# A change to a kernel

A Trainium2 kernel in raw Bass. Each change is traced through the code before it is run; then its result is given, and at the end why.

## The inputs

From the reference program:

~~~python
kernel_name = 'mk_gnn_preln_d4_gnn_r32_c21d67'
~~~

The reference program's inputs, by name, type and shape:

~~~text
x: float32 [3125, 64]
src: int32 [100000]
dst: int32 [100000]
edge_type_200: int32 [100000]
edge_type_8: int32 [100000]
edge_weight: float32 [100000]
L0_gnn_W: float32 [64, 64]
L1_gnn_W_node: float32 [64, 64]
L1_gnn_W_rel: float32 [64, 64]
L1_gnn_attvec: float32 [1, 192]
L1_gnn_rel_emb: float32 [200, 64]
L2_gnn_W: float32 [8, 64, 64]
L3_gnn_Wrel1: float32 [64, 32]
L3_gnn_brel1: float32 [32]
L3_gnn_Wroot1: float32 [64, 32]
L3_gnn_Wrel2: float32 [32, 64]
L3_gnn_brel2: float32 [64]
L3_gnn_Wroot2: float32 [32, 64]
L3_gnn_Wrel3: float32 [64, 64]
L3_gnn_brel3: float32 [64]
L3_gnn_Wroot3: float32 [64, 64]
L3_gnn_Wf1: float32 [129, 32]
L3_gnn_bf1: float32 [32]
L3_gnn_Wr1: float32 [32, 1]
L3_gnn_br1: float32 [1]
L3_gnn_Wf2: float32 [65, 32]
L3_gnn_bf2: float32 [32]
L3_gnn_Wr2: float32 [32, 1]
L3_gnn_br2: float32 [1]
~~~

## The kernel

This version passes the check below. Parts that the changes do not touch are left out, as marked.

~~~python
from contextlib import ExitStack
import concourse.bass as bass
from concourse import mybir
ALU = mybir.AluOpType
ACT = mybir.ActivationFunctionType
AX = mybir.AxisListType
F32 = mybir.dt.float32
F16 = mybir.dt.float16
BF16 = mybir.dt.bfloat16
I32 = mybir.dt.int32
U32 = mybir.dt.uint32
P = 128
N_NODES = 3125
N_EDGES = 100000
D = 64
N_REL = 200
N_TYPE = 8
H1 = 32
EH = 32
CH = -(-N_NODES // P)
NCH = CH + CH % 2
NP_ = NCH * P
FULL = N_NODES // P
TAIL = N_NODES - FULL * P
EP = 125
EC = N_EDGES // EP
RG = 8
NB = CH * CH
G = 4
MAX_TILES = (N_EDGES + (P - 1) * NB) // P
U = 4
TURNS = -(-MAX_TILES // (U * G))
GROUPS = U * TURNS
TILES = (GROUPS + 1) * G
TROWS = -(-TILES // P)
PADS = 192
REC = 8
TW = 288
TD = 200
GW = 256
AW = 72
BANK = 512
APB = BANK // AW
NEG = -1.0e30
EPS = 1e-5
assert EP * EC == N_EDGES and EC % RG == 0 and GROUPS % 2 == 0 and EP <= P
def build(nc, i, out):
    with ExitStack() as ctx:
        program(nc, ctx, i, out)
def program(nc, ctx, i, out):
    names = iter(range(10**6))
    def sb(name, shape, dt, at=ctx):
        return at.enter_context(nc.sbuf_tensor(f"{name}_{next(names)}", shape, dt))
    def sem(name):
        return ctx.enter_context(nc.semaphore(f"{name}_{next(names)}"))
    past = sem("past")
    rec = nc.dram_tensor("rec", [P * TILES, REC], F32, kind="Internal").ap()
    rows = nc.dram_tensor("rows", [3, TILES, P], F16, kind="Internal").ap()
    offs_d = nc.dram_tensor("offs_d", [5 * TROWS, P], I32, kind="Internal").ap()
    xw = nc.dram_tensor("xw", [N_TYPE * NP_, D], F32, kind="Internal").ap()
    acc = ctx.enter_context(nc.psum_tensor("acc", [P, 4 * BANK], F32))
    work = ctx.enter_context(nc.psum_tensor("work", [P, 4 * BANK], F32))
# ... lines 63 to 65 left out
    ident = sb("ident", [P, P], F32)
    zeros = sb("zeros", [P, BANK], BF16)
    src_lo = sb("src_lo", [P, TILES], F32)
    dst_lo = sb("dst_lo", [P, TILES], F32)
    weight = sb("weight", [P, TILES], F32)
    typed_src = sb("typed_src", [P, TILES], U32)
    offs = sb("offs", [1, 5, TROWS * P], I32)
    OFF_GS, OFF_GD, OFF_AD, OFF_AS, OFF_RS = range(5)
    xs = sb("xs", [P, NCH, D], F32)
    hs = sb("hs", [P, NCH, D], F32)
    xt = sb("xt", [P, 2, 2, P], F32)
    deg = sb("deg", [P, NCH], F32)
    def bank_chunks(b):
        lo, hi = b * APB, min((b + 1) * APB, NCH)
        n = hi - lo
        return lo, hi, acc[:, b * BANK:b * BANK + n * AW].rearrange("p (c w) -> p c w", w=AW)
    with ExitStack() as edges:
        bucket = sb("bucket", [EP, EC], F32, edges)
        record = sb("record", [EP, EC, REC], F32, edges)
        iota_b = sb("iota_b", [P, NB], F16, edges)
        onehot = sb("onehot", [EP, RG, NB], BF16, edges)
        ones = sb("ones", [P, P], BF16, edges)
        before = sb("before", [P, P], BF16, edges)
        notbefore = sb("notbefore", [P, P], BF16, edges)
        h_made = [sem(f"h_made{s}") for s in range(2)]
        h_used = [sem(f"h_used{s}") for s in range(2)]
        r_made, r_ready, r_read, r_step = sem("r_made"), sem("r_ready"), sem("r_read"), sem("r_step")
        r_staged, r_sent, r_free = sem("r_staged"), sem("r_sent"), sem("r_free")
        s_in, s_const, s_prep, s_pad, s_x = sem("s_in"), sem("s_const"), sem("s_prep"), sem("s_pad"), sem("s_x")
        with ExitStack() as tmp, nc.Block() as block:
            raw = sb("raw", [EP, 5, EC], I32, tmp)
            part = sb("part", [EP, 4, EC], I32, tmp)
            padrow = sb("padrow", [P, PADS, REC], F32, tmp)
            @block.sync
            def _(sp):
                for n, name in enumerate(("src", "dst", "edge_type_200", "edge_type_8")):
                    sp.dma_start(raw[:, n, :], i[name].rearrange("(p c) -> p c", p=EP)).then_inc(s_in, 16)
                sp.dma_start(raw[:, 4, :].bitcast(F32), i["edge_weight"].rearrange("(p c) -> p c", p=EP)).then_inc(s_in, 16)
                sp.wait_ge(s_const, 3)
                sp.dma_start(xs[:, 0:FULL, :], i["x"][0:FULL * P, :].rearrange("(c p) d -> p c d", p=P)).then_inc(s_x, 16)
                sp.dma_start(xs[0:TAIL, FULL, :], i["x"][FULL * P:N_NODES, :]).then_inc(s_x, 16)
                sp.wait_ge(s_const, 5)
                rec_rows = rec.rearrange("(p t) r -> p (t r)", p=P)
                for a in range(0, TILES, PADS):
                    n = min(PADS, TILES - a)
                    sp.dma_start(rec_rows[:, a * REC:(a + n) * REC],
                                 padrow[:, 0:n, :].rearrange("p t r -> p (t r)")).then_inc(s_pad, 16)
                sp.wait_ge(s_pad, 16 * -(-TILES // PADS))
                sp.wait_ge(s_x, 32)
            @block.gpsimd
            def _(gp):
                for m in h_used + [r_read, r_free]:
                    gp.sem_inc(m, 1)
                gp.memset(record[:, :, 5:REC], 0.0)
                gp.memset(ones[:, :], 1.0).then_inc(s_const, 1)
                gp.memset(zeros[:, :], 0.0).then_inc(s_const, 1)
                gp.memset(xs[:, :, :], 0.0).then_inc(s_const, 1)
                gp.memset(padrow[:, :, :], 0.0).then_inc(s_const, 1)
                gp.wait_ge(s_const, 4)
                gp.memset(padrow[:, :, 0:3], -1.0).then_inc(s_const, 1)
                gp.iota(iota_n[:, :], pattern=[[1, P]], base=0, channel_multiplier=0, allow_small_or_imprecise_dtypes=True)
                gp.iota(lane[:, :], pattern=[[0, 1]], base=0, channel_multiplier=1, allow_small_or_imprecise_dtypes=True)
                gp.iota(lane_hi[:, :], pattern=[[0, 1]], base=P, channel_multiplier=1, allow_small_or_imprecise_dtypes=True)
                gp.iota(iota_b[:, :], pattern=[[1, NB]], base=0, channel_multiplier=0, allow_small_or_imprecise_dtypes=True)
                gp.memset(onehot[:, :, :], 0.0).then_inc(s_const, 1)
            @block.vector
            def _(ve):
                n = 0
                ve.wait_ge(s_in, 16 * 5)
                for j in range(2):
                    ve.tensor_scalar(part[:, j, :], raw[:, j, :], P - 1, None, ALU.bitwise_and).then_inc(s_prep, 1)
                    ve.tensor_scalar(part[:, 2 + j, :], raw[:, j, :], 7, None, ALU.arith_shift_right).then_inc(s_prep, 1)
                ve.wait_ge(s_prep, 4)
                for j in range(2):
                    ve.tensor_copy(record[:, :, j], part[:, j, :])
                ve.tensor_copy(record[:, :, 2], raw[:, 2, :])
                ve.tensor_copy(record[:, :, 3], raw[:, 4, :].bitcast(F32))
                ve.scalar_tensor_tensor(out=record[:, :, 4], in0=raw[:, 3, :], scalar=float(NP_), in1=raw[:, 0, :],
                                        op0=ALU.mult, op1=ALU.add)
                ve.scalar_tensor_tensor(out=bucket[:, :], in0=part[:, 2, :], scalar=float(CH), in1=part[:, 3, :],
                                        op0=ALU.mult, op1=ALU.add)
                ve.wait_ge(s_const, 6)
                ve.tensor_scalar(ident[:, :], iota_n[:, :], lane[:, 0:1], None, ALU.is_equal)
                ve.tensor_scalar(before[:, :], iota_n[:, :], lane[:, 0:1], None, ALU.is_gt)
                ve.tensor_scalar(notbefore[:, :], iota_n[:, :], lane[:, 0:1], None, ALU.is_le)
                ve.memset(hs[:, :, :], 0.0)
                ve.memset(xt[:, :, :, :], 0.0)
        with nc.Block() as block:
            @block.vector
            def _(ve):
                with ve.Fori(0, EC // 2) as t:
                    for s in range(2):
                        ve.wait_ge(h_used[s], t + 1)
                        ve.tensor_scalar(onehot[:, s, :], iota_b[0:EP, :], bucket[:, bass.ds(2 * t + s, 1)], None,
                                         ALU.is_equal).then_inc(h_made[s], 1)
            @block.tensor
            def _(pe):
                for b in range(2):
                    pe.matmul(work[:, b * BANK:(b + 1) * BANK], zeros[:, 0:P], zeros[:, :], start=True, stop=True)
                with pe.Fori(0, EC // 2) as t:
                    for s in range(2):
                        pe.wait_ge(h_made[s], t + 1)
                        pe.matmul(work[:, 0:BANK], ones[0:EP, :], onehot[:, s, 0:BANK], start=False, stop=False, skip_group_check=True)
                        pe.matmul(work[:, BANK:NB], ones[0:EP, :], onehot[:, s, BANK:NB], start=False, stop=False,
                                  skip_group_check=True).then_inc(h_used[s], 1)
        with ExitStack() as tmp:
            base_hi = sb("base_hi", [1, NB], BF16, edges)
            base_lo = sb("base_lo", [1, NB], BF16, edges)
            ni = sb("ni", [P, NB], I32, tmp)
            nt = sb("nt", [P, NB], F32, tmp)
            one_f = sb("one_f", [P, NB], F32, tmp)
            ends = sb("ends", [P, NB], F32, tmp)
            starts = sb("starts", [P, NB], I32, tmp)
            st_a = sb("st_a", [1, NB], I32, tmp)
            less = sb("less", [P, NB], F32, tmp)
            tile_no = sb("tile_no", [P, TROWS], F32, tmp)
            tb = sb("tb", [P, TROWS], F32, tmp)
            steps = sb("steps", [P, CH - 1], F32, tmp)
            ge = sb("ge", [P, TROWS, CH - 1], F32, tmp)
            tcs = sb("tcs", [P, 2, TROWS], F32, tmp)
            tbank = sb("tbank", [P, 2, TROWS], F32, tmp)
            fld = sb("fld", [P, 5, TROWS], F32, tmp)
            fld_t = sb("fld_t", [5 * TROWS, P], I32, tmp)
            s_i, s_v, s_t, s_c, s_o = sem("s_i"), sem("s_v"), sem("s_t"), sem("s_c"), sem("s_o")
            with nc.Block() as block:
                @block.gpsimd
                def _(gp):
                    gp.iota(tile_no[:, :], pattern=[[P, TROWS]], base=0, channel_multiplier=1, allow_small_or_imprecise_dtypes=True)
                    gp.iota(steps[:, :], pattern=[[1, CH - 1]], base=1, channel_multiplier=0, allow_small_or_imprecise_dtypes=True)
                    gp.memset(one_f[:, :], 1.0).then_inc(s_i, 1)
                @block.vector
                def _(ve):
                    n = 0
                    def step(op):
                        nonlocal n
                        op.then_inc(s_v, 1)
                        n += 1
                        ve.wait_ge(s_v, n)
                    ve.wait_ge(s_i, 1)
                    step(ve.tensor_scalar(ni[:, :], work[:, 0:NB], float(P - 1), None, ALU.add))
                    step(ve.tensor_scalar(starts[:, :], ni[:, :], 7, None, ALU.arith_shift_right))
                    step(ve.tensor_copy(nt[:, :], starts[:, :]))
                    step(ve.tensor_tensor_scan(ends[:, :], one_f[:, :], nt[:, :], 0.0, ALU.mult, ALU.add))
                    step(ve.tensor_tensor(starts[:, :], ends[:, :], nt[:, :], ALU.subtract))
                    step(ve.tensor_scalar(st_a[:, :], starts[0:1, :], 31, None, ALU.bitwise_and))
                    step(ve.tensor_scalar(base_lo[:, :], st_a[:, :], float(P), None, ALU.mult))
                    step(ve.tensor_scalar(st_a[:, :], starts[0:1, :], 5, None, ALU.arith_shift_right))
                    step(ve.tensor_scalar(base_hi[:, :], st_a[:, :], float(32 * P), None, ALU.mult))
                    for k in range(TROWS):
                        step(ve.tensor_scalar(less[:, :], ends[:, :], tile_no[:, k:k + 1], None, ALU.is_le))
                        step(ve.tensor_reduce(tb[:, k:k + 1], less[:, :], AX.X, ALU.add))
                    step(ve.tensor_scalar(tb[:, :], tb[:, :], float(NB - 1), None, ALU.min))
                    step(ve.tensor_scalar(less[:, 0:CH - 1], steps[:, :], float(CH), None, ALU.mult))
                    step(ve.tensor_tensor(ge[:, :, :], tb[:, :].unsqueeze(2).to_broadcast([P, TROWS, CH - 1]),
                                          less[:, 0:CH - 1].unsqueeze(1).to_broadcast([P, TROWS, CH - 1]), ALU.is_ge))
                    step(ve.tensor_reduce(tcs[:, 0, :], ge[:, :, :], AX.X, ALU.add))
                    step(ve.scalar_tensor_tensor(out=tcs[:, 1, :], in0=tcs[:, 0, :], scalar=-float(CH), in1=tb[:, :],
                                                 op0=ALU.mult, op1=ALU.add))
                    nb = CH // APB
                    step(ve.tensor_scalar(less[:, 0:nb], steps[:, 0:nb], float(APB), None, ALU.mult))
                    for j in range(2):
                        step(ve.tensor_tensor(ge[:, :, 0:nb], tcs[:, j, :].unsqueeze(2).to_broadcast([P, TROWS, nb]),
                                              less[:, 0:nb].unsqueeze(1).to_broadcast([P, TROWS, nb]), ALU.is_ge))
                        step(ve.tensor_reduce(tbank[:, j, :], ge[:, :, 0:nb], AX.X, ALU.add))
                    step(ve.tensor_scalar(tbank[:, :, :], tbank[:, :, :], float(BANK - APB * AW), None, ALU.mult))
                    for j, f, w in ((0, OFF_GS, TW), (1, OFF_GD, TD)):
                        step(ve.tensor_scalar(fld[:, f, :], tcs[:, j, :], float(w), None, ALU.mult))
                    step(ve.tensor_scalar(fld[:, OFF_RS, :], tcs[:, 0, :], float(P), None, ALU.mult))
                    for j, f in ((0, OFF_AS), (1, OFF_AD)):
                        step(ve.scalar_tensor_tensor(out=fld[:, f, :], in0=tcs[:, j, :], scalar=float(AW), in1=tbank[:, j, :],
                                                     op0=ALU.mult, op1=ALU.add))
                    ve.sem_inc(s_t, 1)
                    ve.wait_ge(s_t, 2)
                    ve.tensor_copy(fld_t[:, :], work[0:5 * TROWS, 3 * BANK:3 * BANK + P]).then_inc(s_c, 1)
                @block.tensor
                def _(pe):
                    pe.wait_ge(s_t, 1)
                    pe.transpose(work[0:5 * TROWS, 3 * BANK:3 * BANK + P], fld[:, :, :].rearrange("p f t -> p (f t)"),
                                 ident[:, :]).then_inc(s_t, 1)
                @block.sync
                def _(sp):
                    sp.wait_ge(s_c, 1)
                    sp.dma_start(offs_d, fld_t[:, :]).then_inc(s_o, 16)
                    sp.wait_ge(s_o, 16)
                    sp.dma_start(offs[:, :, :], offs_d.rearrange("(o f t) p -> o f (t p)", o=1, f=5)).then_inc(s_o, 16)
                    sp.wait_ge(s_o, 32)
        with ExitStack() as tmp:
            junk = sb("junk", [EP, NB], BF16, tmp)
            place = sb("place", [EP, RG], F32, tmp)
            place_i = sb("place_i", [EP, RG], I32, tmp)
            place_lane = sb("place_lane", [EP, RG], I32, tmp)
            place_tile = sb("place_tile", [EP, RG], I32, tmp)
            address = sb("address", [EP, RG], U32, tmp)
            staged = sb("staged", [EP, RG, REC], F32, tmp)
            with nc.Block() as block:
                @block.vector
                def _(ve):
                    with ve.Fori(0, EC // RG) as t:
                        def mark(k):
                            ve.tensor_scalar(onehot[:, k, :], iota_b[0:EP, :], bucket[:, bass.ds(RG * t + k, 1)], None,
                                             ALU.is_equal).then_inc(r_made, 1)
                        mark(0)
                        for k in range(RG):
                            if k + 1 < RG:
                                mark(k + 1)
                            ve.wait_ge(r_ready, RG * t + k + 1)
                            if k == 0:
                                ve.wait_ge(r_made, RG * t + 1)
                            ve.tensor_tensor_reduce(junk[:, :], onehot[:, k, :], work[0:EP, 0:NB], 1.0, 0.0, ALU.mult,
                                                    ALU.add, place[:, k:k + 1]).then_inc(r_read, 1)
                            ve.wait_ge(r_made, RG * t + min(k + 2, RG))
                        ve.wait_ge(r_read, RG * t + RG + 1)
                        ve.tensor_copy(place_i[:, :], place[:, :]).then_inc(r_step, 1)
                        ve.wait_ge(r_step, 3 * t + 1)
                        ve.tensor_scalar(place_lane[:, :], place_i[:, :], P - 1, None, ALU.bitwise_and).then_inc(r_step, 1)
                        ve.tensor_scalar(place_tile[:, :], place_i[:, :], 7, None, ALU.arith_shift_right).then_inc(r_step, 1)
                        ve.wait_ge(r_step, 3 * t + 3)
                        ve.wait_ge(r_free, t + 1)
                        ve.scalar_tensor_tensor(out=address[:, :], in0=place_lane[:, :], scalar=float(TILES), in1=place_tile[:, :],
                                                op0=ALU.mult, op1=ALU.add)
                        ve.tensor_copy(staged[:, :, :], record[:, bass.ds(RG * t, RG), :]).then_inc(r_staged, 1)
                @block.tensor
                def _(pe):
                    def add(which, k):
                        pe.matmul(work[:, 0:BANK], which, onehot[:, k, 0:BANK], start=False, stop=False, skip_group_check=True)
                        return pe.matmul(work[:, BANK:NB], which, onehot[:, k, BANK:NB], start=False, stop=False, skip_group_check=True)
                    for b in range(2):
                        lo, hi = b * BANK, min((b + 1) * BANK, NB)
                        pe.matmul(work[:, b * BANK:(b + 1) * BANK], zeros[:, 0:P], zeros[:, :], start=True, stop=True)
                        for part in (base_hi, base_lo):
                            pe.matmul(work[:, lo:hi], ones[0:1, :], part[0:1, lo:hi], start=False, stop=False, skip_group_check=True)
                    with pe.Fori(0, EC // RG) as t:
                        for k in range(RG):
                            pe.wait_ge(r_read, RG * t + k + 1)
                            add(notbefore[0:EP, :], (k - 1) % RG)
                            pe.wait_ge(r_made, RG * t + k + 1)
                            add(before[0:EP, :], k).then_inc(r_ready, 1)
                @block.gpsimd
                def _(gp):
                    with gp.Fori(0, EC // RG) as t:
                        gp.wait_ge(r_staged, t + 1)
                        gp.sem_inc(past, 1)
                        for k in range(RG):
                            gp.indirect_dma_start(out=rec, out_offset=bass.IndirectOffsetOnAxis(ap=address[:, k:k + 1], axis=0),
                                                  in_=staged[:, k, :], in_offset=None).then_inc(r_sent, 16)
                        gp.wait_ge(r_sent, 16 * RG * t + 16 * RG)
                        gp.sem_inc(r_free, 1)
    with ExitStack() as tmp:
        allrec = sb("allrec", [P, TILES, REC], F32, tmp)
        row_sb = sb("row_sb", [P, 2, 3 * P], F16, tmp)
        s_l, s_u, s_w = sem("s_l"), sem("s_u"), sem("s_w")
        s_tp = [sem(f"s_tp{s}") for s in range(2)]
        s_cp = [sem(f"s_cp{s}") for s in range(2)]
        s_wr = [sem(f"s_wr{s}") for s in range(2)]
        spans = [(a, min(a + P, TILES)) for a in range(0, TILES, P)]
        with nc.Block() as block:
            @block.sync
            def _(sp):
                sp.dma_start(allrec[:, :, :], rec.rearrange("(p t) r -> p t r", p=P)).then_inc(s_l, 16)
                for n, (a, b) in enumerate(spans):
                    sp.wait_ge(s_cp[n % 2], n // 2 + 1)
                    sp.dma_start(rows[:, a:b, :].rearrange("f t e -> t f e"),
                                 row_sb[0:b - a, n % 2, :].rearrange("t (f e) -> t f e", f=3)).then_inc(s_wr[n % 2], 16)
                for s in range(2):
                    sp.wait_ge(s_wr[s], 16 * ((len(spans) + 1 - s) // 2))
            @block.tensor
            def _(pe):
                pe.wait_ge(s_l, 16)
                for n, (a, b) in enumerate(spans):
                    pe.wait_ge(s_cp[n % 2], n // 2)
                    for f in range(3):
                        mm = pe.transpose(work[0:b - a, (n % 2) * BANK + f * P:(n % 2) * BANK + (f + 1) * P],
                                          allrec[:, a:b, f], ident[:, :])
                    mm.then_inc(s_tp[n % 2], 1)
            @block.scalar
            def _(ac):
                for n, (a, b) in enumerate(spans):
                    ac.wait_ge(s_tp[n % 2], n // 2 + 1)
                    if n >= 2:
                        ac.wait_ge(s_wr[n % 2], 16 * (n // 2))
                    ac.copy(row_sb[0:b - a, n % 2, :], work[0:b - a, (n % 2) * BANK:(n % 2) * BANK + 3 * P]).then_inc(s_cp[n % 2], 1)
            @block.vector
            def _(ve):
                ve.wait_ge(s_l, 16)
                ve.tensor_copy(src_lo[:, :], allrec[:, :, 0])
                ve.tensor_copy(dst_lo[:, :], allrec[:, :, 1])
                ve.tensor_copy(weight[:, :], allrec[:, :, 3])
                ve.tensor_copy(typed_src[:, :], allrec[:, :, 4])
# ... lines 354 to 381 left out
    ACC_MAX = (CH - 1) * AW + (CH - 1) // APB * (BANK - APB * AW)
# ... lines 383 to 391 left out
        for what in ("marked", "gathered", "msg", "picked", "added", "part", "near", "kept", "sum"))
# ... lines 393 to 397 left out
    def edge_pass(name, fields, into, width, gathers, kind, share=None, mlp=None):
# ... lines 399 to 404 left out
            def _(gp):
                if counted["pass"]:
                    for m in pass_sems:
                        gp.sem_clear(m)
                for m in first_ones:
                    gp.sem_inc(m, 1)
            if kind == "maximum":
                @block.vector
                def _(ve):
                    ve.memset(cat[:, :, :], NEG)
                    ve.memset(cat2[:, :, :], NEG)
        counted["pass"] += 1
        with nc.Block() as block:
# ... lines 418 to 432 left out
            def _(ve):
                def mark(u, s, t, k):
                    ve.wait_ge(m_loaded[u], 16 * len(need_rows) * (t + 1))
                    ve.wait_ge(m_gathered[s], k + 1)
                    for n, (f, high) in enumerate(fields):
                        op = ve.tensor_scalar(marks[:, s, n, :], bcast[:, u, f, :], (lane_hi if high else lane)[:, 0:1], None,
                                              ALU.is_equal)
                    op.then_inc(m_marked[s], 1)
# ... lines 441 to 454 left out
                def message(g, s, k):
# ... lines 456 to 458 left out
                    if kind == "weighted":
# ... lines 460 to 474 left out
                        ve.scalar_tensor_tensor(out=hid, in0=hid, scalar=0.0, in1=w_out.unsqueeze(1).to_broadcast([P, G, EH]),
                                                op0=ALU.max, op1=ALU.mult).then_inc(m_step, 1)
                        ve.wait_ge(m_step, n0 + 2)
                        ve.tensor_reduce(small[:, s, 0, :], hid, AX.X, ALU.add).then_inc(m_step, 1)
                        ve.wait_ge(m_step, n0 + 3)
                        ve.tensor_scalar(dest[:, bass.ds(G * g, G)], small[:, s, 0, :], b_out, None, ALU.add).then_inc(m_step, 1)
                        ve.sem_inc(m_kept[s], 1)
                    elif kind == "maximum":
# ... lines 483 to 486 left out
                        ve.scalar_tensor_tensor(out=small[:, s, 0, :], in0=small[:, s, 1, :], scalar=0.2,
                                                in1=small[:, s, 1, :], op0=ALU.mult, op1=ALU.max).then_inc(m_step, 1)
                        ve.wait_ge(m_step, n0 + 2)
                        ve.sem_inc(m_part[s], 1)
# ... lines 491 to 523 left out
            if kind == "maximum" or mlp is not None:
                @block.gpsimd
                def _(gp):
                    with gp.Fori(0, TURNS) as t:
                        for u in range(U):
                            g, s, k = U * t + u, u % 2, 2 * t + u // 2
                            if kind == "maximum":
                                gp.wait_ge(m_part[s], k + 1)
                                gp.tensor_copy(edge_a[:, bass.ds(G * g, G)], small[:, s, 0, :]).then_inc(m_kept[s], 1)
                            else:
                                gp.wait_ge(m_kept[s], k + 1)
                                gp.tensor_tensor(wide[:, s, 0:G * EH].rearrange("p (t h) -> p t h", h=EH),
                                                 share[:, bass.ds(G * g, G)].unsqueeze(2).to_broadcast([P, G, EH]),
                                                 mlp[0].unsqueeze(1).to_broadcast([P, G, EH]), ALU.mult).then_inc(m_part[s], 1)
            @block.scalar
            def _(ac):
                with ac.Fori(0, TURNS) as t:
                    for u in range(U):
# ... lines 542 to 546 left out
                        elif kind == "maximum":
                            ac.wait_ge(m_msg[s], k + 1)
                            ac.copy(near[:, s, :], column[into][:, bass.ds(G * g, G)]).then_inc(m_near[s], 1)
                        else:
                            if kind == "softmax":
# ... lines 552 to 554 left out
                            else:
                                factor = near[:, s, :]
                                ac.copy(factor, share[:, bass.ds(G * g, G)]).then_inc(m_near[s], 1)
                            ac.wait_ge(m_near[s], k + 1)
                            ac.wait_ge(m_sum[s], k + 1)
# ... lines 560 to 565 left out
            def _(pe):
                regs = {f: [pe.alloc_register(f"{name}_{f}_{j}") for j in range(2 * G)] for f in kinds + [acc_off[into]]}
                def gather(at, s, k):
                    pe.wait_ge(m_marked[s], k + 2)
                    pe.wait_ge(m_msg[s], k + 1)
# ... lines 571 to 581 left out
                    mm.then_inc(m_gathered[s], 1)
                def add(at, s, k):
                    if kind == "maximum":
                        return
# ... lines 586 to 619 left out
        def _(gp):
            for m in l_tp + l_in + l_xt + l_mm + l_out + l_back:
                gp.sem_inc(m, 1)
            gp.memset(edge_a[:, :], 0.0)
            gp.memset(edge_b[:, :], 0.0)
            gp.memset(cat[:, :, :], 0.0)
            gp.memset(cat2[:, :, :], 0.0)
            gp.memset(t_src[:, :, :], 0.0)
            gp.memset(t_dst[:, :, :], 0.0)
    def linear(name, x, k_dim, m, finish, store=None, chunks=NCH):
# ... lines 630 to 636 left out
        with nc.Block() as block:
            @block.scalar
            def _(ac):
                with ac.Fori(0, chunks // 2) as t:
                    for s in range(2):
                        ac.wait_ge(l_tp[s], t + c0)
                        ac.copy(xt[:, s, 0, 0:k_dim], x(2 * t + s)).then_inc(l_in[s], 1)
                    for s in range(2):
                        ac.wait_ge(l_tp[s], t + c0 + 1)
                        ac.wait_ge(l_mm[s], t + c0)
                        ac.copy(xt[0:k_dim, s, 1, :], turned[s][0:k_dim, :]).then_inc(l_xt[s], 1)
            @block.tensor
            def _(pe):
                with pe.Fori(0, chunks // 2) as t:
                    for s in range(2):
                        pe.wait_ge(l_in[s], t + c0 + 1)
                        pe.wait_ge(l_xt[s], t + c0)
                        pe.transpose(turned[s], xt[:, s, 0, :], ident[:, :]).then_inc(l_tp[s], 1)
                    for s in range(2):
                        pe.wait_ge(l_xt[s], t + c0 + 1)
                        pe.wait_ge(l_out[s], t + c0)
                        pe.matmul(product[s], xt[0:k_dim, s, 1, :], w_sb[0:k_dim, 0:m], start=True, stop=True).then_inc(l_mm[s], 1)
            @block.vector
            def _(ve):
                with ve.Fori(0, chunks // 2) as t:
                    for s in range(2):
                        ve.wait_ge(l_mm[s], t + c0 + 1)
                        if store is not None:
                            ve.wait_ge(l_back[s], t + sent0 + 1)
                        finish(ve, 2 * t + s, s, product[s]).then_inc(l_out[s], 1)
            if store is not None:
                @block.sync
                def _(sp):
                    with sp.Fori(0, chunks // 2) as t:
                        for s in range(2):
                            sp.wait_ge(l_out[s], t + c0 + 1)
                            store(sp, 2 * t + s, s).then_inc(l_sent[s], 16)
                        for s in range(2):
                            sp.wait_ge(l_sent[s], 16 * (t + sent0 + 1))
                            sp.sem_inc(l_back[s], 1)
    def flat(ap):
        return ap.rearrange("p a d -> p (a d)")
    def chunk(buf, c, n):
        return flat(buf[:, bass.ds(c, 1), 0:n])
    def stepper(ve):
        def step(op):
            op.then_inc(s_ve, 1)
            counted["ve"] += 1
            ve.wait_ge(s_ve, counted["ve"])
        return step
    def split(ve, step, x, hi, mid, lo, rest):
        step(ve.tensor_copy(hi, x))
        step(ve.tensor_tensor(rest, x, hi, ALU.subtract))
        step(ve.tensor_copy(mid, rest))
        step(ve.tensor_tensor(lo, rest, mid, ALU.subtract))
    def layernorm(before):
        mean, var = stat[:, 0, :], stat[:, 1, :]
        counted["ac"] += 1
# ... lines 695 to 711 left out
            def _(ac):
                ac.wait_ge(s_ve, counted["sqrt"])
                ac.activation(mean, var, ACT.Sqrt).then_inc(s_ac, 1)
    def weights(loads):
        counted["load"] += 16 * len(loads)
        with nc.Block() as block:
            @block.sync
            def _(sp):
                for dest, what in loads:
                    sp.dma_start(dest, what).then_inc(s_ld, 16)
                sp.wait_ge(s_ld, counted["load"])
    banks = [b for b in range(4) if b * APB < NCH]
# ... lines 724 to 727 left out
        def _(ve):
            step = stepper(ve)
            step(ve.memset(t_src[:, :, 0:3 * W0], 0.0))
            step(ve.memset(t_src[:, :, D:W0], 1.0))
            split(ve, step, hs[:, :, :], t_src[:, :, 0:D], t_src[:, :, W0:W0 + D], t_src[:, :, 2 * W0:2 * W0 + D], cat[:, :, 0:D])
            step(ve.tensor_copy(iota_bf[:, :], iota_n[:, :]))
# ... lines 734 to 738 left out
        def _(ve):
            step = stepper(ve)
            for b in banks:
                lo, hi, a = bank_chunks(b)
                step(ve.tensor_tensor(hs[:, lo:hi, :], hs[:, lo:hi, :], a[:, :, 0:D], ALU.add))
                step(ve.tensor_scalar(deg[:, lo:hi], a[:, :, D], 1.0, None, ALU.max))
            counted["sqrt"] = counted["ve"]
            ve.wait_ge(s_ac, counted["ac"])
            step(ve.reciprocal(deg[:, :], stat[:, 0, :]))
        @block.scalar
        def _(ac):
            ac.wait_ge(s_ve, counted["sqrt"])
            ac.activation(stat[:, 0, :], deg[:, :], ACT.Sqrt).then_inc(s_ac, 1)
# ... lines 752 to 755 left out
        def _(ac):
            ac.activation(hs[:, :, :], cat[:, :, 0:D], ACT.Tanh)
# ... lines 758 to 760 left out
        def _(ve):
            ve.memset(cat2[:, 0:2, 0:D], 0.0)
# ... lines 763 to 768 left out
        def _(ve):
            ve.tensor_copy(w_sb[0:D, 0:D], w_sb[0:D, D:2 * D])
# ... lines 771 to 792 left out
        def _(ve):
            ve.tensor_tensor(cat[:, :, :], cat[:, :, :], cat2[:, :, :], ALU.max)
        @block.gpsimd
        def _(gp):
            for m in x_tp + x_out:
                gp.sem_inc(m, 1)
    with nc.Block() as block:
        @block.scalar
        def _(ac):
            with ac.Fori(0, NCH // 2) as t:
                for s in range(2):
                    ac.wait_ge(x_tp[s], t + 1)
                    ac.copy(xt[:, s, 0, :], chunk(cat, 2 * t + s, P)).then_inc(x_in[s], 1)
        @block.tensor
        def _(pe):
            with pe.Fori(0, NCH // 2) as t:
                for s in range(2):
                    pe.wait_ge(x_in[s], t + 1)
                    pe.wait_ge(x_out[s], t + 1)
                    pe.transpose(work[:, s * BANK:s * BANK + P], xt[:, s, 0, :], ident[:, :]).then_inc(x_tp[s], 1)
        @block.vector
        def _(ve):
            with ve.Fori(0, NCH // 2) as t:
                for s in range(2):
                    ve.wait_ge(x_tp[s], t + 2)
                    ve.tensor_reduce(stat[:, 0, bass.ds(2 * t + s, 1)], work[:, s * BANK:s * BANK + P], AX.X, ALU.max).then_inc(x_out[s], 1)
    with nc.Block() as block:
        @block.vector
        def _(ve):
            split(ve, stepper(ve), stat[:, 0, :], t_src[:, :, 0], t_src[:, :, 1], t_src[:, :, 2], stat[:, 1, :])
# ... lines 823 to 828 left out
        def _(ve):
            step = stepper(ve)
            for b in banks:
                lo, hi, a = bank_chunks(b)
                step(ve.tensor_copy(hs[:, lo:hi, :], a[:, :, 0:D]))
                step(ve.tensor_scalar(deg[:, lo:hi], a[:, :, D], 1e-12, None, ALU.add))
            step(ve.reciprocal(deg[:, :], deg[:, :]))
            step(ve.tensor_tensor(hs[:, :, :], hs[:, :, :], deg[:, :].unsqueeze(2).to_broadcast([P, NCH, D]), ALU.mult))
# ... lines 837 to 847 left out
        def _(gp):
            for m in ty_added:
                gp.sem_inc(m, 1)
    with nc.Block() as block:
        @block.vector
        def _(ve):
            with ve.Fori(0, GROUPS // 2) as t:
                for s in range(2):
                    g = 2 * t + s
                    ve.wait_ge(ty_added[s], t + 1)
                    ve.tensor_tensor(pick_f[:, s, :, :], iota_n[:, :].unsqueeze(1).to_broadcast([P, G, P]),
                                     dst_lo[:, bass.ds(G * g, G)].unsqueeze(2).to_broadcast([P, G, P]),
                                     ALU.is_equal).then_inc(ty_picked[s], 1)
        @block.scalar
        def _(ac):
            with ac.Fori(0, GROUPS // 2) as t:
                for s in range(2):
                    ac.wait_ge(ty_added[s], t + 1)
                    ac.copy(ty_idx[:, s, :], typed_src[:, bass.ds(G * (2 * t + s), G)]).then_inc(ty_chosen[s], 1)
        @block.gpsimd
        def _(gp):
            with gp.Fori(0, GROUPS // 2) as t:
                for s in range(2):
                    gp.wait_ge(ty_chosen[s], t + 1)
                    gp.sem_inc(past, 1)
                    for j in range(G):
                        gp.indirect_dma_start(out=ty_msg[:, s, j, :], out_offset=None, in_=xw,
                                              in_offset=bass.IndirectOffsetOnAxis(ap=ty_idx[:, s, j:j + 1], axis=0)).then_inc(ty_rows[s], 16)
        @block.tensor
        def _(pe):
# ... lines 878 to 912 left out
            def _(ve):
                step = stepper(ve)
                rest = cat2[:, :, 0:k_dim]
                split(ve, step, hs[:, :, 0:k_dim], *(t_src[:, :, q * k_dim:(q + 1) * k_dim] for q in range(3)), rest)
                if net:
                    k3 = 3 * k_dim
                    rest = cat2[:, :, 0:EH]
                    split(ve, step, cat[:, :, 0:EH], *(t_src[:, :, k3 + q * EH:k3 + (q + 1) * EH] for q in range(3)), rest)
                    step(ve.tensor_tensor(cat[:, :, EH:2 * EH], cat[:, :, EH:2 * EH],
                                          biases[:, 1, 0:EH].unsqueeze(1).to_broadcast([P, NCH, EH]), ALU.add))
                    split(ve, step, cat[:, :, EH:2 * EH], *(t_dst[:, :, q * EH:(q + 1) * EH] for q in range(3)), rest)
# ... lines 924 to 927 left out
            def _(ve):
                step = stepper(ve)
                for b in banks:
                    lo, hi, a = bank_chunks(b)
                    step(ve.tensor_copy(cat[:, lo:hi, 0:k_dim], a[:, :, 0:k_dim]))
                step(ve.tensor_copy(cat[:, :, k_dim:2 * k_dim], hs[:, :, 0:k_dim]))
# ... lines 934 to 937 left out
            def _(ve):
                ve.tensor_scalar(hs[:, :, 0:m], hs[:, :, 0:m], 0.0, None, ALU.max)
# ... lines 940 to 952 left out
        def _(ve):
            ve.tensor_tensor(xs[:, :, :], xs[:, :, :], hs[:, :, :], ALU.add)
# ... lines 955 to 957 left out
        def _(sp):
            sp.dma_start(out[0:FULL * P, :].rearrange("(c p) d -> p c d", p=P), xs[:, 0:FULL, :]).then_inc(s_out, 16)
            sp.dma_start(out[FULL * P:N_NODES, :], xs[0:TAIL, FULL, :]).then_inc(s_out, 16)
            sp.wait_ge(s_out, 32)
def kernel(**inputs):
# ... lines 963 to 971 left out
    for name, a in host.items():
        arrays[f"in_{name}"] = a
        aps[name] = nc.dram_tensor(f"in_{name}", a.shape, mybir.dt.from_np(a.dtype), kind="ExternalInput").ap()
    out = nc.dram_tensor("out", (N_NODES, D), mybir.dt.float32, kind="ExternalOutput").ap()
# ... lines 976 to 978 left out
~~~

## The check

Each version is built for the chip and then run in the instruction-level simulator with its race detector on. The run must end, and the outputs must be finite and agree with the reference within bounds. A version can fail by a data race, a semaphore race, a deadlock, NaN or inf, wrong values, a read of memory that it has not written, or a refusal by the build. The simulator fills memory that was never written with NaN and refuses most reads of bytes that still belong to an earlier tile.

## Change 1, to the kernel above

~~~diff
--- before.py
+++ after.py
@@ -24,7 +24,9 @@
 TAIL = N_NODES - FULL * P
 EP = 125
 EC = N_EDGES // EP
-RG = 8
+HALF = EC // 2
+RG = 4
+SLOTS = 2 * RG
 NB = CH * CH
 G = 4
 MAX_TILES = (N_EDGES + (P - 1) * NB) // P
@@ -43,7 +45,7 @@
 APB = BANK // AW
 NEG = -1.0e30
 EPS = 1e-5
-assert EP * EC == N_EDGES and EC % RG == 0 and GROUPS % 2 == 0 and EP <= P
+assert EP * EC == N_EDGES and EC % (4 * RG) == 0 and EP <= P
 def build(nc, i, out):
     with ExitStack() as ctx:
         program(nc, ctx, i, out)
@@ -80,17 +82,17 @@
         n = hi - lo
         return lo, hi, acc[:, b * BANK:b * BANK + n * AW].rearrange("p (c w) -> p c w", w=AW)
     with ExitStack() as edges:
-        bucket = sb("bucket", [EP, EC], F32, edges)
+        bucket = sb("bucket", [EP, EC + 1], F32, edges)
         record = sb("record", [EP, EC, REC], F32, edges)
         iota_b = sb("iota_b", [P, NB], F16, edges)
-        onehot = sb("onehot", [EP, RG, NB], BF16, edges)
+        onehot = sb("onehot", [EP, SLOTS, NB], BF16, edges)
         ones = sb("ones", [P, P], BF16, edges)
         before = sb("before", [P, P], BF16, edges)
         notbefore = sb("notbefore", [P, P], BF16, edges)
-        h_made = [sem(f"h_made{s}") for s in range(2)]
-        h_used = [sem(f"h_used{s}") for s in range(2)]
+        counts = [work[:, 2 * half * BANK:2 * (half + 1) * BANK] for half in range(2)]
+        h_made, h_used = sem("h_made"), sem("h_used")
         r_made, r_ready, r_read, r_step = sem("r_made"), sem("r_ready"), sem("r_read"), sem("r_step")
-        r_staged, r_sent, r_free = sem("r_staged"), sem("r_sent"), sem("r_free")
+        r_staged, r_sent, r_free = ([sem(f"r_{what}{g}") for g in range(2)] for what in ("staged", "sent", "free"))
         s_in, s_const, s_prep, s_pad, s_x = sem("s_in"), sem("s_const"), sem("s_prep"), sem("s_pad"), sem("s_x")
         with ExitStack() as tmp, nc.Block() as block:
             raw = sb("raw", [EP, 5, EC], I32, tmp)
@@ -114,9 +116,12 @@
                 sp.wait_ge(s_x, 32)
             @block.gpsimd
             def _(gp):
-                for m in h_used + [r_read, r_free]:
+                for m in r_free:
                     gp.sem_inc(m, 1)
+                gp.sem_inc(r_read, 2)
+                gp.sem_inc(h_used, SLOTS)
                 gp.memset(record[:, :, 5:REC], 0.0)
+                gp.memset(bucket[:, EC:EC + 1], -1.0)
                 gp.memset(ones[:, :], 1.0).then_inc(s_const, 1)
                 gp.memset(zeros[:, :], 0.0).then_inc(s_const, 1)
                 gp.memset(xs[:, :, :], 0.0).then_inc(s_const, 1)
@@ -142,7 +147,7 @@
                 ve.tensor_copy(record[:, :, 3], raw[:, 4, :].bitcast(F32))
                 ve.scalar_tensor_tensor(out=record[:, :, 4], in0=raw[:, 3, :], scalar=float(NP_), in1=raw[:, 0, :],
                                         op0=ALU.mult, op1=ALU.add)
-                ve.scalar_tensor_tensor(out=bucket[:, :], in0=part[:, 2, :], scalar=float(CH), in1=part[:, 3, :],
+                ve.scalar_tensor_tensor(out=bucket[:, 0:EC], in0=part[:, 2, :], scalar=float(CH), in1=part[:, 3, :],
                                         op0=ALU.mult, op1=ALU.add)
                 ve.wait_ge(s_const, 6)
                 ve.tensor_scalar(ident[:, :], iota_n[:, :], lane[:, 0:1], None, ALU.is_equal)
@@ -153,21 +158,23 @@
         with nc.Block() as block:
             @block.vector
             def _(ve):
-                with ve.Fori(0, EC // 2) as t:
-                    for s in range(2):
-                        ve.wait_ge(h_used[s], t + 1)
-                        ve.tensor_scalar(onehot[:, s, :], iota_b[0:EP, :], bucket[:, bass.ds(2 * t + s, 1)], None,
-                                         ALU.is_equal).then_inc(h_made[s], 1)
+                with ve.Fori(0, HALF // RG) as t:
+                    for k in range(RG):
+                        for half in range(2):
+                            ve.wait_ge(h_used, SLOTS * t + 2 * k + half + 1)
+                            ve.tensor_scalar(onehot[:, 2 * k + half, :], iota_b[0:EP, :],
+                                             bucket[:, bass.ds(RG * t + (half * HALF + k), 1)], None, ALU.is_equal).then_inc(h_made, 1)
             @block.tensor
             def _(pe):
-                for b in range(2):
+                for b in range(4):
                     pe.matmul(work[:, b * BANK:(b + 1) * BANK], zeros[:, 0:P], zeros[:, :], start=True, stop=True)
-                with pe.Fori(0, EC // 2) as t:
-                    for s in range(2):
-                        pe.wait_ge(h_made[s], t + 1)
-                        pe.matmul(work[:, 0:BANK], ones[0:EP, :], onehot[:, s, 0:BANK], start=False, stop=False, skip_group_check=True)
-                        pe.matmul(work[:, BANK:NB], ones[0:EP, :], onehot[:, s, BANK:NB], start=False, stop=False,
-                                  skip_group_check=True).then_inc(h_used[s], 1)
+                with pe.Fori(0, HALF // RG) as t:
+                    for k in range(SLOTS):
+                        pe.wait_ge(h_made, SLOTS * t + k + 1)
+                        to = counts[k % 2]
+                        pe.matmul(to[:, 0:BANK], ones[0:EP, :], onehot[:, k, 0:BANK], start=False, stop=False, skip_group_check=True)
+                        pe.matmul(to[:, BANK:NB], ones[0:EP, :], onehot[:, k, BANK:NB], start=False, stop=False,
+                                  skip_group_check=True).then_inc(h_used, 1)
         with ExitStack() as tmp:
             base_hi = sb("base_hi", [1, NB], BF16, edges)
             base_lo = sb("base_lo", [1, NB], BF16, edges)
@@ -192,6 +199,7 @@
                 def _(gp):
                     gp.iota(tile_no[:, :], pattern=[[P, TROWS]], base=0, channel_multiplier=1, allow_small_or_imprecise_dtypes=True)
                     gp.iota(steps[:, :], pattern=[[1, CH - 1]], base=1, channel_multiplier=0, allow_small_or_imprecise_dtypes=True)
+                    gp.memset(onehot[:, SLOTS - 2:SLOTS, :], 0.0)
                     gp.memset(one_f[:, :], 1.0).then_inc(s_i, 1)
                 @block.vector
                 def _(ve):
@@ -202,7 +210,9 @@
                         n += 1
                         ve.wait_ge(s_v, n)
                     ve.wait_ge(s_i, 1)
-                    step(ve.tensor_scalar(ni[:, :], work[:, 0:NB], float(P - 1), None, ALU.add))
+                    step(ve.tensor_copy(nt[:, :], counts[0][:, 0:NB]))
+                    step(ve.scalar_tensor_tensor(out=ni[:, :], in0=counts[1][:, 0:NB], scalar=float(P - 1), in1=nt[:, :],
+                                                 op0=ALU.add, op1=ALU.add))
                     step(ve.tensor_scalar(starts[:, :], ni[:, :], 7, None, ALU.arith_shift_right))
                     step(ve.tensor_copy(nt[:, :], starts[:, :]))
                     step(ve.tensor_tensor_scan(ends[:, :], one_f[:, :], nt[:, :], 0.0, ALU.mult, ALU.add))
@@ -250,66 +260,81 @@
                     sp.dma_start(offs[:, :, :], offs_d.rearrange("(o f t) p -> o f (t p)", o=1, f=5)).then_inc(s_o, 16)
                     sp.wait_ge(s_o, 32)
         with ExitStack() as tmp:
-            junk = sb("junk", [EP, NB], BF16, tmp)
-            place = sb("place", [EP, RG], F32, tmp)
-            place_i = sb("place_i", [EP, RG], I32, tmp)
-            place_lane = sb("place_lane", [EP, RG], I32, tmp)
-            place_tile = sb("place_tile", [EP, RG], I32, tmp)
-            address = sb("address", [EP, RG], U32, tmp)
-            staged = sb("staged", [EP, RG, REC], F32, tmp)
+            junk = sb("junk", [EP, 4, NB], BF16, tmp)
+            place = sb("place", [EP, 2, SLOTS], F32, tmp)
+            place_i = sb("place_i", [EP, SLOTS], I32, tmp)
+            place_lane = sb("place_lane", [EP, SLOTS], I32, tmp)
+            place_tile = sb("place_tile", [EP, SLOTS], I32, tmp)
+            address = sb("address", [EP, 2, SLOTS], U32, tmp)
+            staged = sb("staged", [EP, 2, SLOTS, REC], F32, tmp)
+            halves = record[:, :, :].rearrange("p (h c) r -> p h c r", h=2)
+            running = [counts[1], counts[0]]
+            CELLS = 2 * SLOTS
             with nc.Block() as block:
                 @block.vector
                 def _(ve):
-                    with ve.Fori(0, EC // RG) as t:
-                        def mark(k):
-                            ve.tensor_scalar(onehot[:, k, :], iota_b[0:EP, :], bucket[:, bass.ds(RG * t + k, 1)], None,
-                                             ALU.is_equal).then_inc(r_made, 1)
-                        mark(0)
-                        for k in range(RG):
-                            if k + 1 < RG:
-                                mark(k + 1)
-                            ve.wait_ge(r_ready, RG * t + k + 1)
-                            if k == 0:
-                                ve.wait_ge(r_made, RG * t + 1)
-                            ve.tensor_tensor_reduce(junk[:, :], onehot[:, k, :], work[0:EP, 0:NB], 1.0, 0.0, ALU.mult,
-                                                    ALU.add, place[:, k:k + 1]).then_inc(r_read, 1)
-                            ve.wait_ge(r_made, RG * t + min(k + 2, RG))
-                        ve.wait_ge(r_read, RG * t + RG + 1)
-                        ve.tensor_copy(place_i[:, :], place[:, :]).then_inc(r_step, 1)
-                        ve.wait_ge(r_step, 3 * t + 1)
-                        ve.tensor_scalar(place_lane[:, :], place_i[:, :], P - 1, None, ALU.bitwise_and).then_inc(r_step, 1)
-                        ve.tensor_scalar(place_tile[:, :], place_i[:, :], 7, None, ALU.arith_shift_right).then_inc(r_step, 1)
-                        ve.wait_ge(r_step, 3 * t + 3)
-                        ve.wait_ge(r_free, t + 1)
-                        ve.scalar_tensor_tensor(out=address[:, :], in0=place_lane[:, :], scalar=float(TILES), in1=place_tile[:, :],
-                                                op0=ALU.mult, op1=ALU.add)
-                        ve.tensor_copy(staged[:, :, :], record[:, bass.ds(RG * t, RG), :]).then_inc(r_staged, 1)
+                    def mark(t, n):
+                        ve.tensor_scalar(onehot[:, n % SLOTS, :], iota_b[0:EP, :],
+                                         bucket[:, bass.ds(2 * RG * t + (n % 2 * HALF + n // 2), 1)], None,
+                                         ALU.is_equal).then_inc(r_made, 1)
+                    mark(0, 0)
+                    mark(0, 1)
+                    with ve.Fori(0, EC // CELLS) as t:
+                        for n in range(CELLS):
+                            mark(t, n + 2)
+                            g, k = n // SLOTS, n % SLOTS
+                            at = (k % 2) * RG + k // 2
+                            ve.wait_ge(r_ready, CELLS * t + n + 1)
+                            ve.wait_ge(r_made, CELLS * t + n + 1)
+                            ve.tensor_tensor_reduce(junk[:, n % 4, :], onehot[:, k, :], running[k % 2][0:EP, 0:NB], 1.0, 0.0, ALU.mult,
+                                                    ALU.add, place[:, g, at:at + 1]).then_inc(r_read, 1)
+                            if k < SLOTS - 1:
+                                continue
+                            ve.wait_ge(r_read, CELLS * t + (g + 1) * SLOTS + 2)
+                            ve.tensor_copy(place_i[:, :], place[:, g, :]).then_inc(r_step, 1)
+                            ve.wait_ge(r_step, 6 * t + 3 * g + 1)
+                            ve.tensor_scalar(place_lane[:, :], place_i[:, :], P - 1, None, ALU.bitwise_and).then_inc(r_step, 1)
+                            ve.tensor_scalar(place_tile[:, :], place_i[:, :], 7, None, ALU.arith_shift_right).then_inc(r_step, 1)
+                            ve.wait_ge(r_step, 6 * t + 3 * g + 3)
+                            ve.wait_ge(r_free[g], t + 1)
+                            ve.scalar_tensor_tensor(out=address[:, g, :], in0=place_lane[:, :], scalar=float(TILES),
+                                                    in1=place_tile[:, :], op0=ALU.mult, op1=ALU.add)
+                            ve.tensor_copy(staged[:, g, :, :].rearrange("p (h c) r -> p h c r", h=2),
+                                           halves[:, :, bass.ds(2 * RG * t + RG * g, RG), :]).then_inc(r_staged[g], 1)
                 @block.tensor
                 def _(pe):
-                    def add(which, k):
-                        pe.matmul(work[:, 0:BANK], which, onehot[:, k, 0:BANK], start=False, stop=False, skip_group_check=True)
-                        return pe.matmul(work[:, BANK:NB], which, onehot[:, k, BANK:NB], start=False, stop=False, skip_group_check=True)
-                    for b in range(2):
-                        lo, hi = b * BANK, min((b + 1) * BANK, NB)
-                        pe.matmul(work[:, b * BANK:(b + 1) * BANK], zeros[:, 0:P], zeros[:, :], start=True, stop=True)
-                        for part in (base_hi, base_lo):
-                            pe.matmul(work[:, lo:hi], ones[0:1, :], part[0:1, lo:hi], start=False, stop=False, skip_group_check=True)
-                    with pe.Fori(0, EC // RG) as t:
-                        for k in range(RG):
-                            pe.wait_ge(r_read, RG * t + k + 1)
-                            add(notbefore[0:EP, :], (k - 1) % RG)
-                            pe.wait_ge(r_made, RG * t + k + 1)
-                            add(before[0:EP, :], k).then_inc(r_ready, 1)
+                    def add(which, n):
+                        to, ones_of = running[n % 2], onehot[:, n % SLOTS, :]
+                        pe.matmul(to[:, 0:BANK], which, ones_of[:, 0:BANK], start=False, stop=False, skip_group_check=True)
+                        return pe.matmul(to[:, BANK:NB], which, ones_of[:, BANK:NB], start=False, stop=False, skip_group_check=True)
+                    for half, to in enumerate(running):
+                        for b in range(2):
+                            lo, hi = b * BANK, min((b + 1) * BANK, NB)
+                            if half == 0:
+                                pe.matmul(to[:, b * BANK:(b + 1) * BANK], zeros[:, 0:P], zeros[:, :], start=True, stop=True)
+                            for part in (base_hi, base_lo):
+                                pe.matmul(to[:, lo:hi], ones[0:1, :], part[0:1, lo:hi], start=False, stop=False, skip_group_check=True)
+                    with pe.Fori(0, EC // CELLS) as t:
+                        for n in range(CELLS):
+                            pe.wait_ge(r_read, CELLS * t + n + 1)
+                            add(notbefore[0:EP, :], n - 2)
+                            pe.wait_ge(r_made, CELLS * t + n + 1)
+                            add(before[0:EP, :], n).then_inc(r_ready, 1)
                 @block.gpsimd
                 def _(gp):
-                    with gp.Fori(0, EC // RG) as t:
-                        gp.wait_ge(r_staged, t + 1)
-                        gp.sem_inc(past, 1)
-                        for k in range(RG):
-                            gp.indirect_dma_start(out=rec, out_offset=bass.IndirectOffsetOnAxis(ap=address[:, k:k + 1], axis=0),
-                                                  in_=staged[:, k, :], in_offset=None).then_inc(r_sent, 16)
-                        gp.wait_ge(r_sent, 16 * RG * t + 16 * RG)
-                        gp.sem_inc(r_free, 1)
+                    with gp.Fori(0, EC // CELLS) as t:
+                        for g in range(2):
+                            gp.wait_ge(r_staged[g], t + 1)
+                            gp.sem_inc(past, 1)
+                            for k in range(SLOTS):
+                                gp.indirect_dma_start(out=rec, out_offset=bass.IndirectOffsetOnAxis(ap=address[:, g, k:k + 1], axis=0),
+                                                      in_=staged[:, g, k, :], in_offset=None).then_inc(r_sent[g], 16)
+                @block.scalar
+                def _(ac):
+                    with ac.Fori(0, EC // CELLS) as t:
+                        for g in range(2):
+                            ac.wait_ge(r_sent[g], 16 * SLOTS * t + 16 * SLOTS)
+                            ac.sem_inc(r_free[g], 1)
     with ExitStack() as tmp:
         allrec = sb("allrec", [P, TILES, REC], F32, tmp)
         row_sb = sb("row_sb", [P, 2, 3 * P], F16, tmp)
~~~

### Trace

1. Inventory.
   - Constants: `HALF=400`, `RG=4`, `SLOTS=8`, with a new assert.
   - `bucket` becomes [125, 801]. `onehot` has 8 slots as before.
   - `counts` are views of `work`: banks 0-1 and banks 2-3.
   - `h_made` and `h_used` become single semaphores. `r_staged`, `r_sent` and `r_free` become pairs.
   - First block: `r_read` is seeded with 2 and `h_used` with 8, column 800 of `bucket` is set to -1, and the bucket output is narrowed.
   - Histogram: 100 trips of 8 cells, into two count areas.
   - Tally: `onehot` slots 6-7 are zeroed and the two counts are summed.
   - Placement: 50 trips of 16 cells, with `junk` four deep and `place`, `address` and `staged` doubled. The wait on `r_sent` moves to ScalarE.

2. Constants. CH=25, NB=625, EC=800, and 800 % 16 = 0, so the assert holds. GROUPS=352 is still even, though no longer asserted. TILES=1412 and TROWS=12. `onehot` is still 8·625·2 = 10000 bytes. `junk` grows by 3750 bytes and the rest by little, in a phase without `raw`, `part` or `allrec`; no space sum is needed.

3. Histogram indices. Vector reads column `RG * t + (half * HALF + k)`, whose last value is 396+400+3 = 799. It fills slot 2k+half. PE reads slot k into `counts[k % 2]`, so bank pair 0-1 holds columns 0-399 and pair 2-3 holds 400-799. The split agrees on both sides.

4. Histogram handshake. At t=0 the waits on `h_used` are 1..8, met by the seed of 8. At t=1, slot 0 waits for 9, which needs PE's first cell. At t=99 the last wait is 800, and the counter holds 8 plus completed cells, so cell 791, the previous user of slot 7, is done. PE waits `h_made` ≥ 8t+k+1. The Trainium skill says matmuls complete in program order, so the increment on the second matmul covers both reads. The seed is added in an earlier block. Nothing closes a cycle.

5. Are all four banks opened? `for b in range(4)` writes 512 zero columns on 128 partitions with `start=True`, so data and written bits are defined everywhere before accumulation.

6. Tally sum. `nt` takes `counts[0]`, then `in0=counts[1][:, 0:NB], ... in1=nt[:, :]` gives c1+127+c0. Only one tensor input is in PSUM, which is what VectorE allows. Each `step` waits, so `nt` is complete before its read. The values are small integers, exact in fp32.

7. Does the offsets transpose destroy counts? It writes `work[0:60, 3*BANK:3*BANK+P]`, in bank 3, over columns 512-639 of `counts[1]`. The count sum was read many steps earlier, and PE waits for `s_t`. Placement later reopens bank 3: `running[0]` is `counts[1]`, and `if half == 0` issues the `start=True` zero matmuls on both its banks. `counts[0]` is not zeroed, and must not be: half 1 has to begin at base plus the half-0 count. The `start=True` transpose clears bits only in its own bank, so banks 0 and 1 keep data and bits, and the base matmuls add there. The overwrite is harmless.

8. Starting values. Even cells (half 0) use `running[0]`, starting at the base. Odd cells use `running[1]`, starting at base plus all half-0 edges of that bucket. Ranks within the halves are therefore disjoint and dense. Base high and low parts are multiples that bf16 holds exactly: tile starts stay near 1401, so the high factor is at most 43.

9. First PE iterations. n=0: `r_read` ≥ 1 against the seed of 2; `add(notbefore, -2)` uses `running[0]`, slot 6. n=1 uses `running[1]`, slot 7. The histogram left ones in both slots, so is that a stray count? `gp.memset(onehot[:, SLOTS - 2:SLOTS, :], 0.0)` in the tally block clears them after the histogram block and before this one. Vector overwrites slot 6 at its n=4, having waited for `r_ready` 4, after PE's n=0 read.

10. Bank exclusion. PE cell n waits `r_read` ≥ 16t+n+1, which is 2 plus reduces, so cell n-2's reduce is complete; that was the last reader of this bank pair. Reduce n waits `r_ready` ≥ 16t+n+1. PE may go on to n+1 on the other pair, but n+2 needs reduce n. VectorE and PE never share a bank. Last trip: PE n=15 waits 800, met by reduces 0..797. No deadlock.

11. Slot reuse. Vector at n marks cell n+2 in the slot of cell n-6. PE reads that slot last at iteration n-4. Vector has passed `r_ready` for n-1, so it is done, and PE at n-1 required reduce n-3, so reduce n-6 is done too. PE iteration n reads slot n-2, overwritten only by mark n+6 at Vector n+4, after `r_ready` n+3. Across trips, marks 16 and 17 become cells 0 and 1 of the next trip, slots 0 and 1, with counts matching: mark 16 is the increment to 16(t+1)+1.

12. Mark indices at the end. t=49, n=15 marks cell 17: 392+400+8 = 800, the added column, written by the GpSimd memset one block before. Cell 16 reads column 400. Neither cell is added or reduced afterwards. The preloop marks use plain integers 0 and 400.

13. Small buffers. `junk` slot n%4 was last written by n-4, complete by step 10. `r_made` ≥ 16t+n+1 gives the fence from mark to reduce that the Trainium skill says same-engine reads need. The copy of `place` waits for 16t+8(g+1)+2, exactly the seed plus all reduces. `r_step` advances 3 per group, 6 per trip, and both waits match. `place_lane` is rewritten at the next group only after a later reduce's `r_read` wait, and that reduce follows the address operation on the in-order queue.

14. Record pairing. Cell k of group g is half k%2, column 8t+4g+k//2, and goes to `at` = (k%2)·4 + k//2. The staged copy takes `halves[:, :, ds(8t+4g, 4), :]` in order h then c, the same position. Last slice: 396..399 in each half. Both sides have shape [125, 2, 4, 8].

15. DMA handshake. GpSimd issues eight scatters per group on `r_sent[g]`. ScalarE waits for 128(t+1), the full total, then raises `r_free[g]`. Vector's next write to `address[:, g]` and `staged[:, g]` waits for t+2. No later DMA on `r_sent[g]` can start before that wait passes, since staging depends on it. So the shared-semaphore hazard that the Trainium skill warns of does not arise.

16. Scatters of both groups may now overlap in flight. Their destinations are distinct addresses by step 8, and pad rows were finished under `s_pad`. Eight unordered scatters to `rec` were already simultaneous. Whether a detector treats sixteen differently is not shown; between these scatters, disjoint bytes need no order. ScalarE's last waits, 6400 on each pair member, finish before the block closes, so the read of `rec` comes after them.

17. Weighing. No fault was found. The riskiest new access is the accumulation of half 1 onto histogram data left in banks 0-1 across the tally, closed by `if half == 0` together with the transpose staying in bank 3. Next is the zero seed of slots 6-7, closed by the new memset. A residual doubt is the wider overlap of scatters. The forecast is a pass.

Verdict before the run: it passes the check (chance of passing: 85 in 100).

### Result

The version passed the check.

## Why change 1 passed

A near version failed with a data race:

~~~text
RaceCondition: Single-core race (core 0)
WRITE(junk_62) without proper synchronization with prior op WRITE(junk_62) which is DVE instruction #870, but this WRITE is only synchronized with DVE instructions through #868.
Prior Instruction I-447 : DVE TENSOR_TENSOR_REDUCE wait:S[r_made_24]>=R[DVE_tmp_443] out=[dt.bfloat16@junk_62_set:[[625, 125], [1, 625]], dt.float32@place_63_set:[[16, 125], [1, 1]]] in=[dt.bfloat16@onehot_18_set:[[5000, 125], [1, 625]], dt.float32@work_set+1024:[[2048, 125], [1, 625]], 0, 1] isa_opcode=174 verify=True op_name=TENSOR_TENSOR_REDUCE rd1_en=True subdim=0 shape=CustomDveShape.TTSS imm2=0.0 row=1 perf_max=0 stateful=False 
[cut]
~~~

From that version to this one (the hunks that bear on the fault; 5 others are left out):

~~~diff
--- before.py
+++ after.py
@@ -260,5 +261,5 @@
                     sp.wait_ge(s_o, 32)
         with ExitStack() as tmp:
-            junk = sb("junk", [EP, NB], BF16, tmp)
+            junk = sb("junk", [EP, 4, NB], BF16, tmp)
             place = sb("place", [EP, 2, SLOTS], F32, tmp)
             place_i = sb("place_i", [EP, SLOTS], I32, tmp)
@@ -286,5 +287,5 @@
                             ve.wait_ge(r_ready, CELLS * t + n + 1)
                             ve.wait_ge(r_made, CELLS * t + n + 1)
-                            ve.tensor_tensor_reduce(junk[:, :], onehot[:, k, :], running[k % 2][0:EP, 0:NB], 1.0, 0.0, ALU.mult,
+                            ve.tensor_tensor_reduce(junk[:, n % 4, :], onehot[:, k, :], running[k % 2][0:EP, 0:NB], 1.0, 0.0, ALU.mult,
                                                     ALU.add, place[:, g, at:at + 1]).then_inc(r_read, 1)
                             if k < SLOTS - 1:
~~~

The easiest place to break is the `junk` output. With `gp.sem_inc(r_read, 2)`, PE cell n waits for `CELLS * t + n + 1`, which proves only the reduces through n-2. Vector's reduce n waits on `r_ready` of cell n, and that wait orders it after reduce n-2 and not after reduce n-1.

The near version wrote `junk[:, :]` in every reduce. Its message fits exactly: the prior write of `junk` is DVE #870, and the next is synchronized only through #868. The named first write reads `work_set+1024`, which is `running[0]`, an even cell; the second is not printed, and is likely the odd cell's reduce that follows it.

`junk[:, n % 4, :]` makes the previous writer reduce n-4, which the chain covers; 16 % 4 = 0 keeps that across trips. The old kernel could keep one `junk` because `r_read` was seeded with 1, so each PE cell waited for the reduce just before.

The deciding rule, from the message, is that two VectorE instructions that write the same bytes need a wait or an explicit drain that orders them. The seed arithmetic comes from the code. Nothing reads `junk`, so harm on a chip is unlikely; not run.

The trace in hindsight. The forecast was right. Steps 10 and 13 decided it: step 10 derives that reduce n-2 is complete, and step 13 applies it to `junk` slot n%4, last written by n-4. One detail is false: step 12 puts the GpSimd memset of column 800 of `bucket` "one block before", but it stands in the first block, with the histogram and tally blocks between it and placement. The order it relies on still holds. The pass settles for the checker the doubt of step 16 about sixteen scatters in flight, and step 7's carry of half-0 counts through the tally. Step 7's "`start=True` transpose" rested on a guess, since the printed `pe.transpose` call has no such argument; its conclusion needs only that the transpose stays in bank 3. Step 17 ranked other accesses as riskiest, while the near run broke at `junk`.

To carry over. When a handshake is loosened from one cell behind to two by a larger semaphore seed, recount for every scratch output, even one never read, which earlier write the waits still prove complete, and compare that with its number of slots.
